# A change to a kernel

A Trainium2 kernel in raw Bass for eight cores. Each change is traced through the code before it is run; then its result is given, and at the end why.

## The inputs

From the reference program:

~~~python
kernel_name = 'mk_sandwich_d1_jaxref_1024_f8de48'
def setup_inputs(seed: int = 0):
    np.random.seed(seed)
    _w = jnp.asarray
    def _L0_attn_setup():
        import math
        import jax, jax.numpy as jnp
        import numpy as np
        NUM_HEAD = 16
        BLOCK_SIZE = 2048
        def get_slopes(n):
            def pow2(n):
                start = 2 ** (-2 ** (-(math.log2(n) - 3)))
                return [start * start ** i for i in range(n)]
            if math.log2(n).is_integer():
                return pow2(n)
            c = 2 ** math.floor(math.log2(n))
            return pow2(c) + get_slopes(2 * c)[0::2][:n - c]
        key = jax.random.key(seed)
        ks = jax.random.split(key, 5)
        B, T, C = (4, 2048, 1024)
        x = jax.random.normal(ks[0], (B, T, C), dtype=jnp.float32)
        Wq = 0.02 * jax.random.normal(ks[1], (C, C), dtype=jnp.float32)
        Wk = 0.02 * jax.random.normal(ks[2], (C, C), dtype=jnp.float32)
        Wv = 0.02 * jax.random.normal(ks[3], (C, C), dtype=jnp.float32)
        Wo = 0.02 * jax.random.normal(ks[4], (C, C), dtype=jnp.float32)
        return {'x': x, 'Wq': Wq, 'Wk': Wk, 'Wv': Wv, 'Wo': Wo}
    _L0_attn_in = _L0_attn_setup()
    def _L0_ffn_setup():
        import jax, jax.numpy as jnp
        import numpy as np
        E = 8
        TOP_K = 2
        LN_EPS = 1e-05
        def _layernorm(x, g, b):
            mu = jnp.mean(x, axis=-1, keepdims=True)
            var = jnp.var(x, axis=-1, keepdims=True)
            return (x - mu) * jax.lax.rsqrt(var + LN_EPS) * g + b
        key = jax.random.key(seed)
        ks = jax.random.split(key, 4)
        B, T, H, HF = (4, 2048, 1024, 2048)
        s_in = 1.0 / np.sqrt(H)
        s_hid = 1.0 / np.sqrt(HF)
        return {'x': jax.random.normal(ks[0], (B, T, H), dtype=jnp.float32), 'ln_g': jnp.ones((H,), dtype=jnp.float32), 'ln_b': jnp.zeros((H,), dtype=jnp.float32), 'rW': jax.random.normal(ks[1], (H, E), dtype=jnp.float32) * s_in, 'rb': jnp.zeros((E,), dtype=jnp.float32), 'W1': jax.random.normal(ks[2], (E, H, HF), dtype=jnp.float32) * s_in, 'b1': jnp.zeros((E, HF), dtype=jnp.float32), 'W2': jax.random.normal(ks[3], (E, HF, H), dtype=jnp.float32) * s_hid, 'b2': jnp.zeros((E, H), dtype=jnp.float32)}
    _L0_ffn_in = _L0_ffn_setup()
    _d = {
        "L0_attn_x": _L0_attn_in["x"],
        "L0_attn_Wq": _L0_attn_in["Wq"],
        "L0_attn_Wk": _L0_attn_in["Wk"],
        "L0_attn_Wv": _L0_attn_in["Wv"],
        "L0_attn_Wo": _L0_attn_in["Wo"],
        "L0_ffn_ln_g": _L0_ffn_in["ln_g"],
        "L0_ffn_ln_b": _L0_ffn_in["ln_b"],
        "L0_ffn_rW": _L0_ffn_in["rW"],
        "L0_ffn_rb": _L0_ffn_in["rb"],
        "L0_ffn_W1": _L0_ffn_in["W1"],
        "L0_ffn_b1": _L0_ffn_in["b1"],
        "L0_ffn_W2": _L0_ffn_in["W2"],
        "L0_ffn_b2": _L0_ffn_in["b2"],
    }
    _x0 = _d["L0_attn_x"]
    _d["L0_attn_x"] = jax.random.normal(jax.random.fold_in(jax.random.key(seed), 1), (8, 2048, 1024), dtype=_x0.dtype)
    del _x0
    return _d
~~~

## The kernel

This version passes the check below. Parts that the changes do not touch are left out, as marked.

~~~python
import math
import contextlib
import numpy as np
import concourse.bass as bass
import concourse.mybir as mybir
from concourse.bass_utils import run_bass_kernel_spmd
F32 = mybir.dt.float32
BF16 = mybir.dt.bfloat16
I32 = mybir.dt.int32
AF = mybir.ActivationFunctionType
ALU = mybir.AluOpType
AX = mybir.AxisListType.X
C = 1024
NH = 16
E = 8
HF = 2048
EPS = 1e-5
T = 2048
NC4 = 4
NPL = 23
BSZ = 256
TABR = 7 * 2048 + NPL * BSZ
SPARE = 256
KB = 1024
GRP = []
# ... lines 26 to 30 left out
NST = _f
NIT = NST + 2
NG = len(GRP)
STEP = [(g, kb) for g in range(NG) for kb in range(GRP[g][3])]
SUBW = [128, 256] + [512] * 6
PLN = 3
def _slopes(n):
    start = 2 ** (-(2 ** (-(math.log2(n) - 3))))
    return [start * start ** i for i in range(n)]
def _mask_counts():
    cnt, n = {}, 0
    for s, (g, kb) in enumerate(STEP):
        if kb >= 4 * GRP[g][0]:
            n += 1
            cnt[s] = n
    return cnt
class Plan:
# ... lines 48 to 94 left out
    def add(self, k):
        self.num[k] = len(self.unit)
        self.unit.append(k)
    def whole(self, it, k):
        self.add(k)
        npart = 4 if k[0] in "QKVO" else 1
        for i in range(npart):
            self.at[it].append((self.num[k], i, npart))
        self.end[it].append(self.num[k])
    def special(self, it, due):
        for d in sorted(due):
            if d[0] <= it:
                due.remove(d)
                kind, o = d[1]
                self.whole(it, d[1])
                if kind == "Z":
                    due.append([it + 3, ("R", o)])
                if kind == "R":
                    self.pos["e2"].setdefault(it + 2, []).append(o)
                    due.append([it + 3, ("P", o)])
                return
    def spread(self, c, p):
        o0 = 4 * (c - 1)
        t0 = 4 * (c + 1)
        if c == 0:
            return {0: [("V", t, 1) for t in range(4)] + [("X", 4)], 1: [("X", 5), ("V", 4, 0)],
                    2: [("X", 6), ("V", 4, 1)], 3: [("X", 7), ("V", 5, 0)], 4: [("V", 5, 1), ("V", 6, 0)],
                    5: [("V", 6, 1)], 6: [("V", 7, 0)], 7: [("V", 7, 1)]}[p]
        if c < 3:
            return {0: [("X", t0)],
                    1: [("X", t0 + 1), ("O", o0, 0), ("O", o0, 1)],
                    2: [("X", t0 + 2), ("V", t0, 0), ("V", t0, 1)],
# ... lines 127 to 131 left out
        if p in (1, 2, 4, 5):
            i = {1: 0, 2: 1, 4: 2, 5: 3}[p]
            return [("O", o0 + i, 0), ("O", o0 + i, 1)]
        return []
def build_core_program():
    nc = bass.Bass("TRN2", target_bir_lowering=False)
    def din(name, shape, dt):
        return nc.dram_tensor(name, shape, dt, kind="ExternalInput").ap()
    def dscr(name, shape, dt):
        return nc.dram_tensor(name, shape, dt, kind="Internal").ap()
# ... lines 142 to 145 left out
    wo_in = din("wo", [128, 8, 1024], F32)
    w1_in = din("w1", [E * 4 * 128, 4096], F32)
    w2_in = din("w2", [E * 4 * 128, 4096], F32)
    b1_in = din("b1h", [E * 128, 16], F32)
    b2_in = din("b2h", [E, C], F32)
# ... lines 151 to 156 left out
    y_out = nc.dram_tensor("y", [T, C], F32, kind="ExternalOutput").ap()
# ... lines 158 to 163 left out
    U = pl.unit
    N = pl.num
    MK = _mask_counts()
    slope = _slopes(NH)
    BLK = [p // 2 + (12 if p % 2 else 0) for p in range(NPL)]
    es = contextlib.ExitStack()
    with es:
        arena = es.enter_context(nc.sbuf_tensor("arena", [128, 208 * KB - 256], mybir.dt.uint8))
        base = nc.lookup_mloc(arena).addr
        def vt(name, shape, dt, off):
            return nc.alloc_sbuf_tensor_at(name, shape, dt, offset=base + off)
        WQ = vt("WQ", [128, 8192], BF16, 0)
        WK = vt("WK", [128, 8192], BF16, 16 * KB)
        WV = vt("WV", [128, 8192], BF16, 32 * KB)
        z1T = [vt("z1Ta", [128, 4096], BF16, 48 * KB), vt("z1Tb", [128, 4096], BF16, 56 * KB)]
        kT = vt("kT", [128, 16384], BF16, 64 * KB)
        VS = vt("VS", [128, 16384], BF16, 96 * KB)
        FS = vt("FS", [128, 1024], BF16, 128 * KB)
        WO = vt("WO", [128, 8192], BF16, 132 * KB)
# ... lines 183 to 187 left out
        zTr = vt("zTr", [128, 1024], BF16, 178 * KB)
        xr = vt("xr", [128, 1024], F32, 180 * KB)
        z1s = vt("z1s", [128, 1024], BF16, 184 * KB)
        at_ = [vt("at0", [128, 1024], F32, 186 * KB), vt("at1", [128, 1024], F32, 190 * KB)]
        xt_ = [vt("xt0", [128, 1024], F32, 194 * KB), vt("xt1", [128, 1024], F32, 198 * KB)]
        zt = vt("zt", [128, 1024], BF16, 202 * KB)
        CB = 204 * KB
        cst = vt("cstS", [128, 96], F32, CB)
        bfc = vt("bfcS", [128, 384], BF16, CB + 384)
        rwg = vt("rwg", [128, 64], BF16, CB + 1152)
        rwb = vt("rwb", [128, 64], BF16, CB + 1280)
        rbc = vt("rbc", [128, 8], F32, CB + 1408)
        rwf = vt("rwf", [128, 64], F32, CB + 1440)
        st1 = vt("st1", [128, 32], F32, CB + 1696)
        stO = vt("stO", [128, 64], F32, CB + 1824)
        rsc = vt("rsc", [128, 128], F32, CB + 2080)
        mrun = vt("mrun", [128, 8], BF16, CB + 2592)
        mcur = vt("mcur", [128, 32], BF16, CB + 2624)
        epsv = vt("epsv", [128, 2], F32, CB + 2688)
        posi = vt("posi", [128, 4], I32, CB + 2720)
        dat = vt("dat", [128, 8], F32, CB + 2752)
        xh = [vt("xh%d" % i, [128, 1024], F32, (148 + 4 * i) * KB) for i in range(4)]
        z1h = [vt("z1h%d" % i, [128, 1024], BF16, (132 + 2 * i) * KB) for i in range(5)]
        ta = [vt("ta%d" % i, [128, 1024], F32, (64 + 4 * i) * KB) for i in range(4)]
        tx = [vt("tx%d" % i, [128, 1024], F32, (80 + 4 * i) * KB) for i in range(4)]
        tz = [vt("tz%d" % i, [128, 1024], BF16, (96 + 2 * i) * KB) for i in range(4)]
        tzT = [vt("tzT%d" % i, [128, 1024], BF16, (104 + 2 * i) * KB) for i in range(4)]
        tst = vt("tst", [128, 128], F32, 112 * KB)
        trs = vt("trs", [128, 512], F32, 113 * KB)
        tpos = vt("tpos", [128, 8], I32, 115 * KB)
        tdat = vt("tdat", [128, 16], F32, 115 * KB + 64)
        xsc = vt("xsc", [128, 1024], F32, 116 * KB)
        W1s = [vt("W1a", [128, 16384], BF16, 0), vt("W1b", [128, 16384], BF16, 64 * KB)]
        W2s = [vt("W2a", [128, 16384], BF16, 32 * KB), vt("W2b", [128, 16384], BF16, 96 * KB)]
        yb = [vt("yb%d" % i, [128, 2048], F32, (132 + 8 * i) * KB) for i in range(2)]
        hT = vt("hT", [128, 4096], BF16, 148 * KB)
        b2s = [vt("b2a", [128, 1024], F32, 156 * KB), vt("b2b", [128, 1024], F32, 160 * KB)]
        zg = [vt("zg%d" % i, [128, 2048], BF16, (164 + 4 * i) * KB) for i in range(3)]
        zT = [vt("zTa", [128, 2048], BF16, 176 * KB), vt("zTb", [128, 2048], BF16, 180 * KB)]
        b1s = [vt("b1s%d" % i, [128, 16], F32, 186 * KB + 64 * i) for i in range(3)]
        lst = [vt("lst%d" % i, [128, 4], F32, 187 * KB + 32 * i) for i in range(6)]
        toki = [vt("toki%d" % i, [128, 2], I32, 188 * KB + 32 * i) for i in range(6)]
        idx = vt("idx", [128, 7 * NPL], I32, 189 * KB)
        fst = vt("fst", [128, 16 * 20], F32, 190 * KB)
        x1f = vt("x1f", [128, 16384], F32, 64 * KB)
        accf = vt("accf", [128, 16384], F32, 0)
# ... lines 234 to 244 left out
        PB = [es.enter_context(nc.psum_tensor("pb%d" % i, [128, 512], F32)) for i in range(8)]
        def pbf(i):
            return PB[i][:, :].bitcast(BF16)
        def ap(t, off, dims):
            a = t if isinstance(t, bass.AP) else t[:, :]
            return bass.AP(tensor=a.tensor, offset=a.offset + off, ap=[a.ap[0]] + dims)
        def sem(name):
            return es.enter_context(nc.semaphore(name))
        s_c, s_c2, s_small = sem("s_c"), sem("s_c2"), sem("s_small")
        s_init = sem("s_init")
        s_xh = [sem("s_xh%d" % i) for i in range(4)]
        s_x, s_st, s_rq, s_z1 = sem("s_x"), sem("s_st"), sem("s_rq"), sem("s_z1")
        s_wq, s_wk = [sem("s_wq%d" % i) for i in range(8)], [sem("s_wk%d" % i) for i in range(8)]
        s_wv, s_wo = [sem("s_wv0"), sem("s_wv1")], sem("s_wo")
        s_fu = sem("s_fu")
        s_f = [sem("s_f0"), sem("s_f1")]
        s_sc, s_ex, s_mk, s_pv = sem("s_sc"), sem("s_ex"), sem("s_mk"), sem("s_pv")
        s_dn, s_nm, s_rc, s_at = sem("s_dn"), sem("s_nm"), sem("s_rc"), sem("s_at")
        s_sa, s_r1, s_x1, s_sx, s_r2, s_u, s_z = (sem("s_sa"), sem("s_r1"), sem("s_x1"), sem("s_sx"), sem("s_r2"),
                                                  sem("s_u"), sem("s_z"))
        s_x0, s_x1s, s_us, s_zs = sem("s_x0"), sem("s_x1s"), sem("s_us"), sem("s_zs")
        s_m, s_d, s_e2, s_ps = sem("s_m"), sem("s_d"), sem("s_e2"), sem("s_ps")
        s_tab, s_ttab = [sem("s_tab0"), sem("s_tab1")], sem("s_ttab")
        s_dd = sem("s_dd")
        s_tx0 = [sem("s_tx0%d" % i) for i in range(4)]
        s_to, s_tsa, s_ta, s_tx, s_tsx, s_tr2, s_tu, s_tz_ = (sem("s_to"), sem("s_tsa"), sem("s_ta"), sem("s_tx"),
                                                             sem("s_tsx"), sem("s_tr2"), sem("s_tu"), sem("s_tz"))
        s_tzt, s_tze, s_trt, s_tlg, s_tm, s_td, s_te2, s_tp, s_tps = (
            sem("s_tzt"), sem("s_tze"), sem("s_trt"), sem("s_tlg"), sem("s_tm"), sem("s_td"), sem("s_te2"),
            sem("s_tp"), sem("s_tps"))
        s_idx = sem("s_idx")
        s_wf = [[sem("s_wf%d_%d" % (h, q)) for q in range(8)] for h in range(2)]
        s_ls = [sem("s_ls%d" % i) for i in range(6)]
        s_li = sem("s_li")
        s_zg = [sem("s_zg%d" % i) for i in range(3)]
        s_b1 = [sem("s_b1%d" % i) for i in range(3)]
        s_b2 = [sem("s_b20"), sem("s_b21")]
        s_t, s_te, s_h, s_ge, s_m2, s_ye, s_y, s_ad = (sem("s_t"), sem("s_te"), sem("s_h"), sem("s_ge"), sem("s_m2"),
                                                       sem("s_ye"), sem("s_y"), sem("s_ad"))
        s_x1l = [sem("s_x1l%d" % i) for i in range(4)]
        s_al = [sem("s_al%d" % i) for i in range(8)]
        s_fs, s_fr, s_fo, s_yo = sem("s_fs"), sem("s_fr"), sem("s_fo"), sem("s_yo")
        def evacuated(e, n):
            e.wait_ge(s_f[n % 2], n // 2 + 1)
        def off0(s):
            g, kb = STEP[s]
            return max(0, kb - 4 * GRP[g][0]) * 128
        block = es.enter_context(nc.Block())
        @block.sync
        def _(e):
            e.dma_start(out=xh[0][:, :], in_=x_in[0:128, :]).then_inc(s_xh[0], 16)
            e.dma_start(out=bfc[:, :], in_=bfc_in).then_inc(s_c, 16)
            e.dma_start(out=xh[1][:, :], in_=x_in[128:256, :]).then_inc(s_xh[1], 16)
            e.dma_start(out=FS[:, :], in_=f_in).then_inc(s_c2, 16)
            for t in range(2, 4):
                e.dma_start(out=xh[t][:, :], in_=x_in[t * 128:(t + 1) * 128, :]).then_inc(s_xh[t], 16)
            e.dma_start(out=cst[:, :], in_=cst_in).then_inc(s_c, 16)
            e.dma_start(out=rwf[:, :], in_=rw_in).then_inc(s_c2, 16)
            e.dma_start(out=xr[:, :], in_=x_in[512:640, :]).then_inc(s_x, 16)
            e.wait_ge(s_fu, N[("Q", 0, 1)] + 1)
            e.dma_start(out=tab, in_=tab0_in).then_inc(s_dd, 16)
            e.dma_start(out=zd[T:T + SPARE, :], in_=z0_in).then_inc(s_dd, 16)
            e.dma_start(out=accd[T:T + SPARE, :], in_=x_in[0:SPARE, :]).then_inc(s_dd, 16)
            for it in range(NIT + 6):
                for t in pl.pos["lns"].get(it + 4, []) if it else \
                        [t for k in range(5) for t in pl.pos["lns"].get(k, [])]:
                    e.wait_ge(s_z1, t)
                    e.dma_start(out=xr[:, :], in_=x_in[t * 128:(t + 1) * 128, :]).then_inc(s_x, 16)
                for o in pl.pos["sa"].get(it, []):
                    if o >= 2:
                        e.wait_ge(s_x1s, 16 * (o - 1))
                        e.wait_ge(s_u, o - 1)
                    e.dma_start(out=xt_[o % 2][:, :], in_=x_in[o * 128:(o + 1) * 128, :]).then_inc(s_x0, 16)
                for o in pl.pos["x1"].get(it - 1, []):
                    e.wait_ge(s_x1, o + 1)
                    e.dma_start(out=x1d[o * 128:(o + 1) * 128, :], in_=xt_[o % 2][:, :]).then_inc(s_x1s, 16)
                    e.wait_ge(s_x1s, 16 * (o + 1))
                for o in pl.pos["z"].get(it - 1, []):
                    e.wait_ge(s_u, o + 1)
                    e.dma_start(out=accd[o * 128:(o + 1) * 128, :], in_=at_[o % 2][:, :]).then_inc(s_us, 16)
                    e.wait_ge(s_z, o + 1)
                    e.dma_start(out=zd[o * 128:(o + 1) * 128, :], in_=zt[:, :]).then_inc(s_zs, 16)
                    e.wait_ge(s_us, 16 * (o + 1))
                    e.wait_ge(s_zs, 16 * (o + 1))
            e.wait_ge(s_sc, 2 * NST)
            for i in range(4):
                e.dma_start(out=tx[i][:, :], in_=x_in[(12 + i) * 128:(13 + i) * 128, :]).then_inc(s_tx0[i], 16)
            for i in range(4):
                o = 12 + i
                e.wait_ge(s_tx, i + 1)
                e.dma_start(out=x1d[o * 128:(o + 1) * 128, :], in_=tx[i][:, :]).then_inc(s_x1s, 16)
                e.wait_ge(s_tz_, i + 1)
                e.dma_start(out=zd[o * 128:(o + 1) * 128, :], in_=tz[i][:, :]).then_inc(s_zs, 16)
                e.wait_ge(s_tu, i + 1)
                e.dma_start(out=accd[o * 128:(o + 1) * 128, :], in_=ta[i][:, :]).then_inc(s_us, 16)
            e.wait_ge(s_x1s, 16 * 16)
            e.wait_ge(s_m2, 16 * 22)
            for k in range(4):
                e.dma_start(out=x1f[:, k * 4096:(k + 1) * 4096].rearrange("p (t c) -> p t c", t=4),
                            in_=x1d[k * 512:(k + 1) * 512, :].rearrange("(t p) c -> p t c", p=128)
                            ).then_inc(s_x1l[k], 16)
            e.wait_ge(s_m2, 16 * 23)
            e.wait_ge(s_ad, 32 * NPL)
            for k in range(8):
                e.dma_start(out=accf[:, k * 2048:(k + 1) * 2048].rearrange("p (t c) -> p t c", t=2),
                            in_=accd[k * 256:(k + 1) * 256, :].rearrange("(t p) c -> p t c", p=128)
                            ).then_inc(s_al[k], 16)
            for t in range(16):
                e.wait_ge(s_fo, t + 1)
                e.dma_start(out=y_out[t * 128:(t + 1) * 128, :], in_=accf[:, t * 1024:(t + 1) * 1024]
                            ).then_inc(s_yo, 16)
            e.wait_ge(s_yo, 16 * 16)
        @block.gpsimd
        def _(e):
            def wqk(dc):
                e.dma_start(out=WQ[:, dc * 1024:(dc + 1) * 1024], in_=wq_in[:, dc, :]).then_inc(s_wq[dc], 16)
                e.dma_start(out=WK[:, dc * 1024:(dc + 1) * 1024], in_=wk_in[:, dc, :]).then_inc(s_wk[dc], 16)
            last_w = e.to_reg(E * 512 - 1)
            last_b2 = e.to_reg(E - 1)
            wqk(0)
            for half in range(2):
                e.dma_start(out=WV[:, :].rearrange("p (cc d) -> p cc d", cc=8)[:, :, half * 512:(half + 1) * 512],
                            in_=wv_in[:, :, half * 512:(half + 1) * 512]).then_inc(s_wv[half], 16)
                if half == 0:
                    e.wait_ge(s_xh[3], 16)
                    wqk(1)
            for dc in range(2, 8):
                wqk(dc)
            for it in range(NIT + 6):
                if it == 10:
                    e.wait_ge(s_fu, N[("X", 4)] + 1)
                    e.dma_start(out=WO[:, :], in_=wo_in.rearrange("p cc d -> p (cc d)")).then_inc(s_wo, 16)
                for n in pl.end[it - 1] if 1 <= it <= NIT else []:
                    if U[n][0] == "P":
                        o = U[n][1]
                        if o == 0:
                            e.wait_ge(s_dd, 48)
                        e.wait_ge(s_ps, o + 1)
                        for k in range(2):
                            e.indirect_dma_start(
                                out=tab, out_offset=bass.IndirectOffsetOnAxis(
                                    posi[:, (o % 2) * 2 + k:(o % 2) * 2 + k + 1], 0),
                                in_=dat[:, (o % 2) * 4 + 2 * k:(o % 2) * 4 + 2 * k + 2], in_offset=None
                            ).then_inc(s_tab[o % 2], 16)
            e.wait_ge(s_fu, N[("K", 3, 7)] + 1)
            for q in range(4):
                e.dma_start(out=W1s[0][:, q * 4096:(q + 1) * 4096], in_=w1_in[q * 128:(q + 1) * 128, :]
                            ).then_inc(s_wf[0][q], 16)
            for q in range(4):
                e.dma_start(out=W2s[0][:, q * 4096:(q + 1) * 4096], in_=w2_in[q * 128:(q + 1) * 128, :]
                            ).then_inc(s_wf[0][4 + q], 16)
            e.wait_ge(s_tps, 1)
            for i in range(4):
                for k in range(2):
                    e.indirect_dma_start(
                        out=tab, out_offset=bass.IndirectOffsetOnAxis(tpos[:, k * 4 + i:k * 4 + i + 1], 0),
                        in_=tdat[:, (i * 2 + k) * 2:(i * 2 + k) * 2 + 2], in_offset=None).then_inc(s_ttab, 16)
            def list_gather(p):
                e.indirect_dma_start(out=lst[p % 6][:, :], out_offset=None, in_=tab4,
                                     in_offset=bass.IndirectOffsetOnAxis(idx[:, p:p + 1], 0)).then_inc(s_ls[p % 6], 16)
            def z_gather(p):
                e.wait_ge(s_li, p + 1)
                if p >= 3:
                    e.wait_ge(s_t, 2 * (p - 2))
                for i in range(2):
                    e.indirect_dma_start(out=zg[p % 3][:, i * 1024:(i + 1) * 1024], out_offset=None, in_=zd,
                                         in_offset=bass.IndirectOffsetOnAxis(toki[p % 6][:, i:i + 1], 0)).then_inc(s_zg[p % 3], 16)
            def b1_gather(p):
                if p >= 3:
                    e.wait_ge(s_ge, 16 * (p - 2))
                e.indirect_dma_start(out=b1s[p % 3][:, :], out_offset=None, in_=b1_in,
                                     in_offset=bass.IndirectOffsetOnAxis(idx[:, 6 * NPL + p:6 * NPL + p + 1], 0)).then_inc(s_b1[p % 3], 16)
            def b2_gather(p):
                if p >= 2:
                    e.wait_ge(s_y, p - 1)
                e.indirect_dma_start(out=b2s[p % 2][:, :], out_offset=None, in_=b2_in,
                                     in_offset=bass.IndirectOffsetOnAxis(idx[:, 5 * NPL + p:5 * NPL + p + 1], 0),
                                     bounds_check=last_b2, oob_is_err=False).then_inc(s_b2[p % 2], 16)
            def w_gather(p, q):
                h = p % 2
                if p >= 2:
                    if q < 4:
                        e.wait_ge(s_h, 16 * (p - 2) + 4 * (q + 1))
                    else:
                        e.wait_ge(s_m2, 16 * (p - 2) + 4 * (q - 3))
                src = w1_in if q < 4 else w2_in
                col = (1 + q % 4) * NPL + p
                dst = W1s[h] if q < 4 else W2s[h]
                e.indirect_dma_start(out=dst[:, (q % 4) * 4096:(q % 4 + 1) * 4096], out_offset=None, in_=src,
                                     in_offset=bass.IndirectOffsetOnAxis(idx[:, col:col + 1], 0),
                                     bounds_check=last_w, oob_is_err=False).then_inc(s_wf[h][q], 16)
            def y_scatter(p):
                e.wait_ge(s_y, p + 1)
                if p >= 1:
                    e.wait_ge(s_ad, 32 * p)
                for i in range(2):
                    e.indirect_dma_start(out=accd, out_offset=bass.IndirectOffsetOnAxis(toki[p % 6][:, i:i + 1], 0),
                                         in_=yb[p % 2][:, i * 1024:(i + 1) * 1024], in_offset=None,
                                         compute_op=ALU.add).then_inc(s_ad, 16)
# ... lines 444 to 453 left out
            z_gather(1)
            e.wait_ge(s_us, 16 * 16)
            e.wait_ge(s_x1s, 16 * 16)
            for q in range(8):
                w_gather(1, q)
# ... lines 459 to 477 left out
        def _(e):
            def unit_part(n, i, npart):
# ... lines 480 to 485 left out
                if kind == "X":
                    t = k[1]
                    e.wait_ge(s_z1, t + 1)
                    src = z1h[t] if t < 5 else z1s
                    for cc in range(8):
                        r = e.transpose(pbf(bk)[:, cc * 128:(cc + 1) * 128], src[:, cc * 128:(cc + 1) * 128], ident)
                elif kind in "QK":
                    c, dc = k[1], k[2]
                    W = WQ if kind == "Q" else WK
# ... lines 495 to 498 left out
                    for cc in range(lo, hi):
                        r = e.matmul(PB[bk][:, :], W[:, dc * 1024 + cc * 128:dc * 1024 + cc * 128 + 128],
                                     z1T[c % 2][:, cc * 512:(cc + 1) * 512], start=(cc == 0), stop=(cc == 7))
                elif kind == "V":
                    t, half = k[1], k[2]
                    c, j = t // 4, t % 4
# ... lines 505 to 507 left out
                    for cc in range(lo, hi):
                        r = e.matmul(PB[bk][:, :], z1T[c % 2][:, cc * 512 + j * 128:cc * 512 + j * 128 + 128],
                                     WV[:, cc * 1024 + half * 512:cc * 1024 + half * 512 + 512],
                                     start=(cc == 0), stop=(cc == 7))
                elif kind == "O":
                    o, half = k[1], k[2]
                    c, j = o // 4, o % 4
# ... lines 515 to 521 left out
                elif kind == "Z":
                    o = k[1]
                    e.wait_ge(s_z, o + 1)
                    for cc in range(8):
                        r = e.transpose(pbf(bk)[:, cc * 128:(cc + 1) * 128], zt[:, cc * 128:(cc + 1) * 128], ident)
# ... lines 527 to 541 left out
                if i == npart - 1:
                    r.then_inc(s_fu, 1)
            def scores(s):
                g, kb = STEP[s]
# ... lines 546 to 550 left out
                for hp in range(2):
# ... lines 552 to 554 left out
                    e.matmul(PB[2 * (s % 2) + hp][:, q0:512],
                             kT[r0:r0 + 64, p * 2048 + kb * 128:p * 2048 + kb * 128 + 128],
                             qT[g % 2][r0:r0 + 64, q0:512], start=True, stop=True,
                             tile_position=(r0, 0)).then_inc(s_sc, 1)
            def weighted(s):
                g, kb = STEP[s]
                c, p, f, kn = GRP[g]
                q0 = off0(s)
                if kb == 0 and g >= 1:
                    e.wait_ge(s_dn, g)
                    e.wait_ge(s_nm, g)
                if g == 0:
                    evacuated(e, N[("V", kb, 0)])
                if kb == 0 and c == 0 and p == 4:
                    for t in range(4):
                        evacuated(e, N[("V", t, 1)])
                if kb == 0 and c >= 1 and p == 0:
                    for t in range(4 * c, 4 * c + 4):
                        evacuated(e, N[("V", t, 0)])
# ... lines 574 to 592 left out
            for it in range(NIT):
                if it < NST:
                    scores(it)
                for (n, i, npart) in pl.at[it]:
# ... lines 597 to 601 left out
            def out_part(i, lo, hi):
                for cc in range(lo, hi):
                    for half in range(2):
                        r = e.matmul(PB[tbk[i][half]][:, :], aT[1][:, cc * 512 + i * 128:cc * 512 + i * 128 + 128],
                                     WO[:, cc * 1024 + half * 512:cc * 1024 + half * 512 + 512],
                                     start=(cc == 0), stop=(cc == 7))
                return r
            e.wait_ge(s_ex, 2 * NST)
            e.wait_ge(s_at, 31)
            out_part(0, 0, 7)
# ... lines 612 to 646 left out
                r = e.matmul(PB[3][:, i * 8:i * 8 + 8], cmask, mcur[:, i * 8:i * 8 + 8], start=False, stop=True)
            r.then_inc(s_tp, 1)
            def turn(p):
                e.wait_ge(s_zg[p % 3], 32 * (p // 3 + 1))
                for k in range(2):
                    if p >= 1:
                        e.wait_ge(s_te, 2 * (p - 1) + k + 1)
                    for j in range(4):
                        for i in range(2):
                            cc = 4 * k + j
                            r = e.transpose(pbf(6 + k)[:, j * 256 + i * 128:j * 256 + i * 128 + 128],
                                            zg[p % 3][:, i * 1024 + cc * 128:i * 1024 + cc * 128 + 128], ident)
                    r.then_inc(s_t, 1)
            e.wait_ge(s_tps, 1)
            turn(0)
            for p in range(NPL):
                h = p % 2
                e.wait_ge(s_te, 2 * (p + 1))
                for fc in range(16):
                    if fc % 4 == 0:
                        e.wait_ge(s_wf[h][fc // 4], 16 * (p // 2 + 1))
                    if 16 * p + fc >= 2:
                        e.wait_ge(s_ge, 16 * p + fc - 1)
                    for cc in range(8):
                        w0 = (fc // 4) * 4096 + cc * 512 + (fc % 4) * 128
                        r = e.matmul(PB[4 + fc % 2][:, 0:256], W1s[h][:, w0:w0 + 128],
                                     zT[h][:, cc * 256:(cc + 1) * 256], start=(cc == 0), stop=(cc == 7))
                    r.then_inc(s_h, 1)
                if p + 1 < NPL:
                    turn(p + 1)
                if p >= 1:
                    e.wait_ge(s_ye, 4 * p)
                for fc in range(16):
                    e.wait_ge(s_ge, 16 * p + fc + 1)
                    if fc % 4 == 0:
                        e.wait_ge(s_wf[h][4 + fc // 4], 16 * (p // 2 + 1))
                    for i in range(2):
                        for hs in range(2):
                            r = e.matmul(PB[2 * i + hs][:, :], hT[:, fc * 256 + i * 128:fc * 256 + i * 128 + 128],
                                         W2s[h][:, fc * 1024 + hs * 512:fc * 1024 + hs * 512 + 512],
                                         start=(fc == 0), stop=(fc == 15))
                    r.then_inc(s_m2, 1)
        @block.scalar
        def _(e):
            def rs(st, v, o):
                e.activation(st[:, o:o + 1], st[:, v:v + 1], AF.Ln, bias=epsv[:, 0:1], scale=1.0)
                e.drain()
                return e.activation(st[:, o + 1:o + 2], st[:, o:o + 1], AF.Exp, bias=0.0, scale=-0.5)
            def rs2(st, v, o):
                e.activation(st[:, o:o + 1], st[:, v:v + 1], AF.Ln, bias=epsv[:, 0:1], scale=1.0)
                e.drain()
                e.activation(st[:, o + 1:o + 2], st[:, o:o + 1], AF.Exp, bias=0.0, scale=-0.5)
                e.activation(st[:, o + 2:o + 3], st[:, o:o + 1], AF.Exp, bias=0.0, scale=-1.0)
                e.drain()
                e.activation(st[:, o + 3:o + 4], st[:, o + 2:o + 3], AF.Ln, bias=epsv[:, 1:2], scale=-EPS)
                e.drain()
                return e.activation(st[:, o + 4:o + 5], st[:, o + 3:o + 4], AF.Exp, bias=0.0, scale=-0.5)
            def ln_r(t):
                sp = st1[:, (t % 2) * 16:(t % 2) * 16 + 16]
                e.wait_ge(s_st, t + 1)
                rs(sp, 13, 14).then_inc(s_rq, 1)
# ... lines 708 to 710 left out
            for it in range(NIT + 20):
                if it < NST:
                    g, kb = STEP[it]
                    c, p, f, kn = GRP[g]
                    q0 = off0(it)
                    w = SUBW[p]
                    for hp in range(2):
                        h = 2 * p + hp
                        e.wait_ge(s_sc, 2 * it + hp + 1)
                        if it >= 4:
                            e.wait_ge(s_pv, it - 3)
# ... lines 722 to 727 left out
                for g in range(NG):
                    c, p, f, kn = GRP[g]
                    if f + kn + 1 == it:
                        e.wait_ge(s_pv, f + kn)
# ... lines 732 to 738 left out
                for n in pl.end[it] if it < NIT else []:
                    if U[n][0] == "O":
                        o, half = U[n][1], U[n][2]
                        e.wait_ge(s_fu, n + 1)
                        if o >= 2 and half == 0:
                            e.wait_ge(s_us, 16 * (o - 1))
                            e.wait_ge(s_z, o - 1)
                        e.copy(at_[o % 2][:, half * 512:(half + 1) * 512], PB[6 + n % 2][:, :]
                               ).then_inc(s_f[n % 2], 1)
                for t in pl.pos["lnr"].get(it, []):
# ... lines 749 to 759 left out
            def norm_in(i):
                st = tst[:, i * 32:i * 32 + 32]
                e.wait_ge(s_tsa, i + 1)
                rs(st, 13, 14)
                e.activation(st[:, 24:25], st[:, 12:13], AF.Copy, bias=0.0, scale=-1.0)
                e.drain()
                e.activation(st[:, 25:26], st[:, 24:25], AF.Copy, bias=0.0, scale=st[:, 15:16])
                e.drain()
                for half in range(2):
                    r = e.activation(ta[i][:, half * 512:(half + 1) * 512], PB[tbk[i][half]][:, :], AF.Identity,
                                     bias=st[:, 25:26], scale=st[:, 15:16])
                r.then_inc(s_ta, 1)
            def second(i):
                st = tst[:, i * 32:i * 32 + 32]
                e.wait_ge(s_tsx, i + 1)
                rs2(st, 17, 18).then_inc(s_tr2, 1)
            def evac_z(i):
                e.wait_ge(s_tzt, i + 1)
                e.copy(tzT[i][:, :], pbf(tbk[i][0])).then_inc(s_tze, 1)
            for j in range(7):
                if 0 <= j - 2 < 4:
                    evac_z(j - 2) if j - 2 < 0 else None
                if j < 4:
                    norm_in(j)
                if 0 <= j - 1 < 4:
                    second(j - 1)
                if 0 <= j - 2 < 4:
                    evac_z(j - 2)
            e.wait_ge(s_td, 1)
            e.activation(trs[:, 244:248], trs[:, 240:244], AF.Exp, bias=0.0, scale=1.0).then_inc(s_te2, 1)
            for p in range(NPL):
                e.wait_ge(s_b1[p % 3], 16 * (p // 3 + 1))
                if p >= 1:
                    e.wait_ge(s_m2, 16 * p)
                for fc in range(16):
                    e.wait_ge(s_h, 16 * p + fc + 1)
                    e.activation(hT[:, fc * 256:(fc + 1) * 256], PB[4 + fc % 2][:, 0:256], AF.Gelu,
                                 bias=b1s[p % 3][:, fc:fc + 1], scale=1.0).then_inc(s_ge, 1)
            for t in range(16):
                st = fst[:, t * 20:t * 20 + 20]
                e.wait_ge(s_fs, t + 1)
                rs(st, 13, 14)
                e.activation(st[:, 16:17], st[:, 12:13], AF.Copy, bias=0.0, scale=-1.0)
                e.drain()
                e.activation(st[:, 17:18], st[:, 16:17], AF.Copy, bias=0.0, scale=st[:, 15:16])
                e.drain()
                e.activation(accf[:, t * 1024:(t + 1) * 1024], accf[:, t * 1024:(t + 1) * 1024], AF.Identity,
                             bias=st[:, 17:18], scale=st[:, 15:16]).then_inc(s_fr, 1)
        @block.vector
        def _(e):
            def stats(st, so, do, b0, b1):
                e.bn_stats(st[:, so:so + 6], b0)
                e.bn_stats(st[:, so + 6:so + 12], b1)
                e.drain()
                return e.bn_aggr(st[:, do:do + 2], st[:, so:so + 12])
            def halves(b):
                return b[:, 0:512], b[:, 512:1024]
            def ln_s(t):
                sp = st1[:, (t % 2) * 16:(t % 2) * 16 + 16]
                xb = xh[t] if t < 4 else xr
                if t < 4:
                    e.wait_ge(s_xh[t], 16)
                else:
                    e.wait_ge(s_x, 16 * (t - 3))
                if t >= 2:
                    e.wait_ge(s_z1, t - 1)
                stats(sp, 0, 12, *halves(xb)).then_inc(s_st, 1)
            def ln_z(t):
                sp = st1[:, (t % 2) * 16:(t % 2) * 16 + 16]
                xb = xh[t] if t < 4 else xr
                zb = z1h[t] if t < 5 else z1s
                e.wait_ge(s_rq, t + 1)
                if t >= 6:
                    e.wait_ge(s_fu, N[("X", t - 1)] + 1)
                e.tensor_scalar(zb[:, :], xb[:, :], sp[:, 12:13], sp[:, 15:16], ALU.subtract, ALU.mult
                                ).then_inc(s_z1, 1)
            def top2(q, nt, logits, bc_rb, rel):
                def b3(off):
                    return ap(q, off, [[8, nt], [1, 8]])
                def col(off):
                    return ap(q, off, [[1, nt]])
                def spread(off):
                    return ap(q, off, [[1, nt], [0, 8]])
                rv = ap(rev, 0, [[0, nt], [1, 8]])
                s = 48 * nt
# ... lines 845 to 868 left out
            def picks(q, nt, tok, dt_):
                s = 48 * nt
                e.tensor_scalar(ap(q, s + 14 * nt, [[1, nt]]), ap(q, s + 13 * nt, [[1, nt]]), 1.0, None, ALU.add)
                e.drain()
                e.reciprocal(ap(q, s + 15 * nt, [[1, nt]]), ap(q, s + 14 * nt, [[1, nt]]))
                e.drain()
                e.tensor_copy(ap(dt_, 1, [[4, nt]]), ap(q, s + 15 * nt, [[1, nt]]))
                e.tensor_tensor(ap(dt_, 3, [[4, nt]]), ap(q, s + 15 * nt, [[1, nt]]), ap(q, s + 13 * nt, [[1, nt]]),
                                ALU.mult)
                e.tensor_copy(ap(dt_, 0, [[4, nt], [2, 2]]), ap(tok, 0, [[1, nt], [0, 2]]))
            def rows(q, nt, ranks, rel, pos):
                s = 48 * nt
                for k in range(2):
                    r = e.tensor_tensor(ap(q, (32 + 8 * k) * nt, [[8, nt], [1, 8]]), ranks,
                                        ap(q, (16 + 8 * k) * nt, [[8, nt], [1, 8]]), ALU.mult)
                if rel is not None:
                    r.then_inc(rel, 1)
                e.drain()
                e.reduce_sum(ap(q, s + 6 * nt, [[1, 2 * nt]]), ap(q, 32 * nt, [[8, 2 * nt], [1, 8]]), axis=AX)
                e.drain()
                return e.tensor_tensor(pos, ap(q, s + 6 * nt, [[1, 2 * nt]]), ap(q, s + 8 * nt, [[1, 2 * nt]]), ALU.add)
            def evac(n):
                k = U[n]
                kind = k[0]
                bk = 6 + n % 2
                e.wait_ge(s_fu, n + 1)
                if kind == "X":
                    t = k[1]
                    c, j = t // 4, t % 4
                    e.tensor_copy(ap(z1T[c % 2], j * 128, [[512, 8], [1, 128]]),
                                  pbf(bk).rearrange("p (cc t) -> p cc t", cc=8)).then_inc(s_f[n % 2], 1)
                elif kind == "Q":
                    c, dc = k[1], k[2]
                    e.tensor_copy(qT[(8 * c + dc) % 2][:, :], PB[bk][:, :]).then_inc(s_f[n % 2], 1)
                elif kind == "K":
                    c, dc = k[1], k[2]
                    e.tensor_copy(kT[:, dc * 2048 + c * 512:dc * 2048 + c * 512 + 512], PB[bk][:, :]
                                  ).then_inc(s_f[n % 2], 1)
                elif kind == "V":
                    t, half = k[1], k[2]
                    if n < pl.nhead:
                        e.wait_ge(s_c2, 32)
                    e.tensor_tensor(VS[:, t * 1024 + half * 512:t * 1024 + half * 512 + 512],
                                    PB[bk][:, :], FS[:, half * 512:half * 512 + 512], ALU.mult
                                    ).then_inc(s_f[n % 2], 1)
                elif kind == "C":
                    e.tensor_tensor(rbc[:, :], PB[bk][:, 0:8], rbrow, ALU.add).then_inc(s_f[n % 2], 1)
                elif kind == "Z":
# ... lines 917 to 955 left out
            for it in range(NIT + 20):
# ... lines 957 to 974 left out
                for o in pl.pos["sa"].get(it, []):
                    evacuated(e, N[("O", o, 0)])
                    evacuated(e, N[("O", o, 1)])
                    if o >= 2:
                        e.wait_ge(s_r2, o - 1)
                    stats(stO[:, (o % 2) * 32:(o % 2) * 32 + 32], 0, 12, *halves(at_[o % 2])).then_inc(s_sa, 1)
                for o in pl.pos["x1"].get(it, []):
                    st = stO[:, (o % 2) * 32:(o % 2) * 32 + 32]
# ... lines 983 to 986 left out
                    e.drain()
                    e.tensor_tensor(xt_[o % 2][:, :], at_[o % 2][:, :], xt_[o % 2][:, :], ALU.add).then_inc(s_x1, 1)
                    e.drain()
                for o in pl.pos["sx"].get(it, []):
                    stats(stO[:, (o % 2) * 32:(o % 2) * 32 + 32], 0, 16, *halves(xt_[o % 2])).then_inc(s_sx, 1)
                for o in pl.pos["u"].get(it, []):
                    st = stO[:, (o % 2) * 32:(o % 2) * 32 + 32]
                    e.wait_ge(s_r2, o + 1)
                    e.tensor_scalar(at_[o % 2][:, :], xt_[o % 2][:, :], st[:, 16:17], st[:, 19:20],
                                    ALU.subtract, ALU.mult).then_inc(s_u, 1)
                    e.drain()
                for o in pl.pos["z"].get(it, []):
                    st = stO[:, (o % 2) * 32:(o % 2) * 32 + 32]
                    if o >= 1:
                        e.wait_ge(s_fu, N[("Z", o - 1)] + 1)
                        e.wait_ge(s_zs, 16 * o)
                    e.tensor_scalar(zt[:, :], at_[o % 2][:, :], st[:, 22:23], None, ALU.mult).then_inc(s_z, 1)
                for g in range(NG):
                    c, p, f, kn = GRP[g]
                    if f + kn + 2 == it:
                        if p == 0 and c >= 2:
                            e.wait_ge(s_fu, N[("O", 4 * (c - 2) + 3, 1)] + 1)
                        if p < PLN:
                            e.wait_ge(s_dn, g + 1)
# ... lines 1011 to 1018 left out
            def t_stats(i):
                e.wait_ge(s_to, i + 1)
                stats(tst[:, i * 32:i * 32 + 32], 0, 12, PB[tbk[i][0]][:, :], PB[tbk[i][1]][:, :]).then_inc(s_tsa, 1)
            def t_x1(i):
                st = tst[:, i * 32:i * 32 + 32]
                e.wait_ge(s_ta, i + 1)
                e.wait_ge(s_tx0[i], 16)
                e.tensor_tensor(tx[i][:, :], ta[i][:, :], tx[i][:, :], ALU.add).then_inc(s_tx, 1)
                e.drain()
                stats(st, 0, 16, *halves(tx[i])).then_inc(s_tsx, 1)
            def t_z(i):
                st = tst[:, i * 32:i * 32 + 32]
                e.wait_ge(s_tr2, i + 1)
                e.tensor_scalar(ta[i][:, :], tx[i][:, :], st[:, 16:17], st[:, 19:20], ALU.subtract, ALU.mult
                                ).then_inc(s_tu, 1)
                e.drain()
                e.tensor_scalar(tz[i][:, :], ta[i][:, :], st[:, 22:23], None, ALU.mult).then_inc(s_tz_, 1)
# ... lines 1036 to 1100 left out
            def tokens(p):
                e.wait_ge(s_ls[p % 6], 16 * (p // 6 + 1))
                if p >= 6:
                    e.wait_ge(s_ad, 32 * (p - 5))
                e.tensor_copy(toki[p % 6][:, :], ap(lst[p % 6], 0, [[2, 2]])).then_inc(s_li, 1)
            def turned(p):
                for k in range(2):
                    e.wait_ge(s_t, 2 * p + k + 1)
                    for j in range(4):
                        cc = 4 * k + j
                        r = e.tensor_scalar(zT[p % 2][:, cc * 256:(cc + 1) * 256], pbf(6 + k)[:, j * 256:(j + 1) * 256],
                                            gcol[:, cc:cc + 1], bcol[:, cc:cc + 1], ALU.mult, ALU.add)
                    r.then_inc(s_te, 1)
# ... lines 1114 to 1116 left out
            for p in range(NPL):
# ... lines 1118 to 1123 left out
                for i in range(2):
                    for hs in range(2):
                        y0 = i * 1024 + hs * 512
                        e.tensor_tensor(yb[p % 2][:, y0:y0 + 512], PB[2 * i + hs][:, :],
                                        b2s[p % 2][:, hs * 512:(hs + 1) * 512], ALU.add).then_inc(s_ye, 1)
                e.drain()
                for i in range(2):
# ... lines 1131 to 1147 left out
def _host_consts():
    import ml_dtypes
    BF = ml_dtypes.bfloat16
# ... lines 1151 to 1171 left out
    def f32(a):
        return np.asarray(a, np.float32)
    def by_col(w):
        return np.ascontiguousarray(f32(w).reshape(8, 128, 8, 128).transpose(1, 2, 0, 3).reshape(128, 8, 1024))
    def by_row(w):
        return np.ascontiguousarray(f32(w).reshape(8, 128, 1024).transpose(1, 0, 2))
# ... lines 1178 to 1197 left out
~~~

## The check

Each version is built for the chip and then run in the instruction-level simulator with its race detector on. The run must end, and the outputs must be finite and agree with the reference within bounds. A version can fail by a data race, a semaphore race, a deadlock, NaN or inf, wrong values, a read of memory that it has not written, or a refusal by the build. The simulator fills memory that was never written with NaN and refuses most reads of bytes that still belong to an earlier tile. The race detector takes semaphore waits and drains, with what follows from them, as order. Queue order serves between TensorE's matmuls and transposes, except in the row-tile case below; on another engine it does not order a compute instruction's write after an earlier compute instruction's read, whatever the distance. It also counts as data races, when nothing orders them, two engines on one PSUM bank and 32-partition quadrant, reads included; two matmuls from different row tiles of one tiling mode into one bank and quadrant; and two Pool instructions in which different Q7 cores both read or both write the same 16 partitions, the cores being counted from each operand's start partition. A wait on an engine's compute instruction covers its earlier compute instructions. Most reads of SBUF or PSUM bytes last written under another tensor's name are refused, padding included.

## Change 1, to the kernel above

~~~diff
--- before.py
+++ after.py
@@ -209,7 +209,7 @@
         xh = [vt("xh%d" % i, [128, 1024], F32, (148 + 4 * i) * KB) for i in range(4)]
         z1h = [vt("z1h%d" % i, [128, 1024], BF16, (132 + 2 * i) * KB) for i in range(5)]
         ta = [vt("ta%d" % i, [128, 1024], F32, (64 + 4 * i) * KB) for i in range(4)]
-        tx = [vt("tx%d" % i, [128, 1024], F32, (80 + 4 * i) * KB) for i in range(4)]
+        tx = [xt_[0], xt_[1], xr, at_[1]]
         tz = [vt("tz%d" % i, [128, 1024], BF16, (96 + 2 * i) * KB) for i in range(4)]
         tzT = [vt("tzT%d" % i, [128, 1024], BF16, (104 + 2 * i) * KB) for i in range(4)]
         tst = vt("tst", [128, 128], F32, 112 * KB)
@@ -286,6 +286,7 @@
         s_fs, s_fr, s_fo, s_yo = sem("s_fs"), sem("s_fr"), sem("s_fo"), sem("s_yo")
         def evacuated(e, n):
             e.wait_ge(s_f[n % 2], n // 2 + 1)
+        HB = [4, 5, 4, 5, 0, 1, 2, 3, 4, 5, 0, 1, 2, 3, 4, 5]
         def off0(s):
             g, kb = STEP[s]
             return max(0, kb - 4 * GRP[g][0]) * 128
@@ -326,7 +327,11 @@
                     e.dma_start(out=zd[o * 128:(o + 1) * 128, :], in_=zt[:, :]).then_inc(s_zs, 16)
                     e.wait_ge(s_us, 16 * (o + 1))
                     e.wait_ge(s_zs, 16 * (o + 1))
-            e.wait_ge(s_sc, 2 * NST)
+            e.wait_ge(s_u, 12)
+            e.wait_ge(s_us, 16 * 12)
+            e.wait_ge(s_x1s, 16 * 12)
+            e.wait_ge(s_z, 12)
+            e.wait_ge(s_z1, 16)
             for i in range(4):
                 e.dma_start(out=tx[i][:, :], in_=x_in[(12 + i) * 128:(13 + i) * 128, :]).then_inc(s_tx0[i], 16)
             for i in range(4):
@@ -370,7 +375,28 @@
                     wqk(1)
             for dc in range(2, 8):
                 wqk(dc)
+            def first_w1(q):
+                e.dma_start(out=W1s[0][:, q * 4096:(q + 1) * 4096], in_=w1_in[q * 128:(q + 1) * 128, :]
+                            ).then_inc(s_wf[0][q], 16)
+            def first_w2(q):
+                e.dma_start(out=W2s[0][:, q * 4096:(q + 1) * 4096], in_=w2_in[q * 128:(q + 1) * 128, :]
+                            ).then_inc(s_wf[0][4 + q], 16)
+            it_c3 = GRP[24][2]
             for it in range(NIT + 6):
+                if it == it_c3 + 4:
+                    e.wait_ge(s_fu, N[("K", 3, 0)] + 1)
+                    e.wait_ge(s_fu, N[("V", 15, 1)] + 1)
+                    for q in range(3):
+                        first_w2(q)
+                if it == it_c3 + 16 * 2 + 4:
+                    e.wait_ge(s_fu, N[("K", 3, 3)] + 1)
+                    first_w1(0)
+                    first_w1(2)
+                if it == it_c3 + 16 * 6 + 4:
+                    e.wait_ge(s_fu, N[("K", 3, 7)] + 1)
+                    first_w1(1)
+                    first_w1(3)
+                    first_w2(3)
                 if it == 10:
                     e.wait_ge(s_fu, N[("X", 4)] + 1)
                     e.dma_start(out=WO[:, :], in_=wo_in.rearrange("p cc d -> p (cc d)")).then_inc(s_wo, 16)
@@ -386,13 +412,6 @@
                                     posi[:, (o % 2) * 2 + k:(o % 2) * 2 + k + 1], 0),
                                 in_=dat[:, (o % 2) * 4 + 2 * k:(o % 2) * 4 + 2 * k + 2], in_offset=None
                             ).then_inc(s_tab[o % 2], 16)
-            e.wait_ge(s_fu, N[("K", 3, 7)] + 1)
-            for q in range(4):
-                e.dma_start(out=W1s[0][:, q * 4096:(q + 1) * 4096], in_=w1_in[q * 128:(q + 1) * 128, :]
-                            ).then_inc(s_wf[0][q], 16)
-            for q in range(4):
-                e.dma_start(out=W2s[0][:, q * 4096:(q + 1) * 4096], in_=w2_in[q * 128:(q + 1) * 128, :]
-                            ).then_inc(s_wf[0][4 + q], 16)
             e.wait_ge(s_tps, 1)
             for i in range(4):
                 for k in range(2):
@@ -665,17 +684,22 @@
                 for fc in range(16):
                     if fc % 4 == 0:
                         e.wait_ge(s_wf[h][fc // 4], 16 * (p // 2 + 1))
-                    if 16 * p + fc >= 2:
+                    if fc in (2, 3):
                         e.wait_ge(s_ge, 16 * p + fc - 1)
+                    elif fc >= 8:
+                        e.wait_ge(s_ge, 16 * p + fc - 5)
+                    elif p >= 1 and fc < 2:
+                        e.wait_ge(s_ge, 16 * p - 1 + fc)
+                    elif p >= 1:
+                        e.wait_ge(s_ye, 4 * (p - 1) + fc - 3)
                     for cc in range(8):
                         w0 = (fc // 4) * 4096 + cc * 512 + (fc % 4) * 128
-                        r = e.matmul(PB[4 + fc % 2][:, 0:256], W1s[h][:, w0:w0 + 128],
+                        r = e.matmul(PB[HB[fc]][:, 0:256], W1s[h][:, w0:w0 + 128],
                                      zT[h][:, cc * 256:(cc + 1) * 256], start=(cc == 0), stop=(cc == 7))
                     r.then_inc(s_h, 1)
                 if p + 1 < NPL:
                     turn(p + 1)
-                if p >= 1:
-                    e.wait_ge(s_ye, 4 * p)
+                e.wait_ge(s_ge, 16 * p + 14)
                 for fc in range(16):
                     e.wait_ge(s_ge, 16 * p + fc + 1)
                     if fc % 4 == 0:
@@ -793,7 +817,7 @@
                     e.wait_ge(s_m2, 16 * p)
                 for fc in range(16):
                     e.wait_ge(s_h, 16 * p + fc + 1)
-                    e.activation(hT[:, fc * 256:(fc + 1) * 256], PB[4 + fc % 2][:, 0:256], AF.Gelu,
+                    e.activation(hT[:, fc * 256:(fc + 1) * 256], PB[HB[fc]][:, 0:256], AF.Gelu,
                                  bias=b1s[p % 3][:, fc:fc + 1], scale=1.0).then_inc(s_ge, 1)
             for t in range(16):
                 st = fst[:, t * 20:t * 20 + 20]
~~~

### Trace

1. Hunks, in order.
 - `tx = [xt_[0], xt_[1], xr, at_[1]]`: the tail's x tiles move from 80–96 KB to 194, 198, 180 and 190 KB.
 - `HB`: a bank table for the W1 outputs.
 - Sync: `s_sc` wait removed. Waits on `s_u`, `s_us`, `s_x1s`, `s_z` and `s_z1` added before the `tx` loads.
 - Pool: `first_w1`/`first_w2` are issued inside the `it` loop. The block after the loop, with its wait on K(3,7), is removed.
 - PE: the W1 loop uses `PB[HB[fc]]` with new waits, and `s_ye, 4 * p` is replaced by `s_ge, 16 * p + 14`.
 - ScalarE: the Gelu reads `PB[HB[fc]]`.

2. Are the four new homes free when sync loads them? The last user of `xt_[0]`/`xt_[1]` is o=10/11. `x1` writes them, `sx` and `u` read them, and the x1d DMA reads them. `s_u >= 12` covers the vector accesses and `s_x1s >= 192` covers the DMAs. `at_[1]` is read by `z` (`s_z >= 12`) and by the accd DMA (`s_us >= 192`). `xr` is last read by `ln_z(15)`, the 16th `s_z1`. That increment also needs every earlier `xr` load to have landed. `O` units in the loop stop at o=11, because the tail handles 12..15, so nothing writes `at_[1]` again. The removed `s_sc` wait protected kT at 80–96 KB, which sync no longer writes. The loads are clean, and the handles are the same objects, so the names agree.

3. First weights. `W2s[0]` spans 32–64 KB in 8 KB quarters: q=0,1 lie over WV, q=2 over z1Ta, q=3 over z1Tb. q 0..2 wait for K(3,0) and V(15,1). Chunk 3 uses `z1T[1]`, so z1Ta's last readers are the chunk 2 units. Pair 7 of chunk 2 has to be projected before its attention, while K(3,0) serves the chunk after it. q=3 waits for K(3,7). `W1s[0]` q=0 covers WQ dc 0..3 (2 KB each) and q=2 covers WK dc 0..3, behind K(3,3). q=1 and q=3 come behind K(3,7). The placement of Q before K is in lines left out, and the old wait on K(3,7) leaned on the same order. Each `s_wf[0][q]` still gets exactly one 16. Casting f32 to bf16 is legal from Pool.

4. Can Pool's earlier blocking close a cycle? At `it_c3 + 36` it waits for K(3,3), needed by pair 3, whose scores begin near `it_c3 + 48`. PE would depend on Pool only through vector waiting on `s_tab` before reusing `posi`, which alternates by o%2. Two P units of one parity lie more than those 12 iterations apart, since `special` spaces each o through Z, R and P with one O unit pair per p. The same holds at 100 against 112. No cycle appears in the printed lines.

5. Bank reuse, trip p=0. fc 0,1 write banks 4,5 with no wait, as before. fc 2 waits `s_ge >= 1` (fc 0 read) and fc 3 waits 2. fc 4..7 write banks 0..3 with no wait. Their previous readers are the tail's vector and scalar work. PE has passed `s_tps >= 1` and `s_te >= 2` (from `turned(0)`) by then, and routing needed the `tzT` evacuations, which follow `norm_in` on ScalarE. fc 8 waits 3 (bank 4, fc 2), fc 9 waits 4, fc 10 waits 5 (bank 0, fc 4), fc 13 waits 8 (bank 3, fc 7), fc 14 waits 9 (fc 8), and fc 15 waits 10 (fc 9). All match.

6. Middle trip p=5. fc 0 waits 79, which is fc 14 of p=4, and fc 1 waits 80. fc 4 waits `s_ye >= 17`, the first add of p=4, reading bank 0. fc 7 waits 20, bank 3, so the removed `s_ye, 4 * p` = 20 is already met. Before W2, `s_ge >= 94` covers fc 10..13, the last readers of banks 0..3. For p=22, fc 4 waits 85 and W2 waits 366, by the same arithmetic. No two engines meet on one bank there.

7. Does the earlier `s_ye` wait deadlock? It needs the adds of p-1, which need `s_m2 >= 16 * p`, already issued by PE. The printed z and w gather waits ask at most for PE work before that point. The Pool steady loop is left out, but no printed wait points forward.

8. Who overwrites the new homes afterwards? `fst` at 190 KB lies on `tx[3]`, and is used only after `accf` is loaded, which sync issues behind `s_x1s, 16 * 16`. The `xt_` range has no printed FFN tenant. `xr` at 180–184 KB coincides exactly with `zTb`, `[128, 2048]` BF16 at 180 KB. `zT[1]` is first written by vector in `turned(1)`.

9. Question: is `turned(1)` ordered after the DMA `out=x1d[...], in_=tx[i]` for i=2, which reads `xr`? That DMA's completion is visible only in `s_x1s`, and the full 256 is needed to be sure. `turned(1)` waits `s_t >= 3`. PE's `turn(1)` waits `s_zg[1] >= 32`. That comes from `z_gather(1)` on Pool, and Pool prints `z_gather(1)` first and only afterwards `e.wait_ge(s_us, 16 * 16)` and `e.wait_ge(s_x1s, 16 * 16)`. These waits guard `w_gather(1)`, which overwrites 64 KB upward, where `tx` and `ta` used to sit together. They come too late for `zTb`.

10. Other routes to the same order. PE's W1 work for p=0 needs `s_wf[0]`, `s_te` and `s_ge`, and none carries `s_x1s`. Sync issues the three tail stores per i waiting only on `s_tx`, `s_tz_` and `s_tu`, and waits for `s_x1s` after all of them. A complete `s_zs` proves the zd stores, not the x1d store. The Trainium skill's DMA page says completion is not FIFO per issuing engine and that only the full 16 means all data landed. Vector's own reads of `xr` in `t_x1(2)` and `t_z(2)` are ordered through `s_tps` and `s_t`, but not the DMA's read. Lines 444–453 and 1036–1123 are partly left out. A wait on `s_x1s` in them would make the printed Pool wait redundant, and the old layout needed none.

11. Weighing. Bank arithmetic, weight prefetch and the loads into the new tiles all close. What stays open is the write of `zT[1]` at 180 KB by `turned(1)` against the x1d store still reading `tx[2]` = `xr`, with no printed semaphore between them. In time the store should be long finished, so values would be right, but the detector goes by order. The forecast is a data race report, with the unseen lines as the chief doubt.

Verdict before the run: it fails with a data race (chance of passing: 30 in 100).

### Result

The version passed the check.

## Why change 1 passed

A near version failed with a data race:

~~~text
RaceCondition: Single-core race (core 0)
WRITE(idx_139) without proper synchronization with prior op READ(at0_65) that updates s_x1s to 256, but this WRITE only waited on s_x1s >= 192. The prior op is SDMA packets on HWDGE queue of SP (qSPDynamicHW) engines 0,1,2,3,4,5,6,7,8,9,10,11,12,13,14,15 (#84 on engine 0).
Prior Instruction I-349 :  SP DMACopy out=[dt.float32@x1d_set+1966080:[[1024, 128], [1, 1024]]] in=[dt.float32@at0_65_set:[[1024, 128], [1, 1024]]] queue=qSPDynamicHW mode=Copy oob_is_err=True cce_op=AluOpType.bypass single_packet=False ant_dge_precooked=True  update:S[s_x1s]+=16
[cut]
~~~

From that version to this one (the hunks that bear on the fault; 3 others are left out):

~~~diff
--- before.py
+++ after.py
@@ -210,5 +210,5 @@
         z1h = [vt("z1h%d" % i, [128, 1024], BF16, (132 + 2 * i) * KB) for i in range(5)]
         ta = [vt("ta%d" % i, [128, 1024], F32, (64 + 4 * i) * KB) for i in range(4)]
-        tx = [xt_[0], xt_[1], xr, at_[0]]
+        tx = [xt_[0], xt_[1], xr, at_[1]]
         tz = [vt("tz%d" % i, [128, 1024], BF16, (96 + 2 * i) * KB) for i in range(4)]
         tzT = [vt("tzT%d" % i, [128, 1024], BF16, (104 + 2 * i) * KB) for i in range(4)]
~~~

The riskiest point is the late x1d stores, which still read the borrowed tiles when the FFN reuses their bytes. The near version put `tx[3]` in `at_[0]`, at 186–190 KB, the same range as `b1s`, `lst`, `toki` and `idx`. `idx` begins at 189 KB. The message names the read of `at0_65` into x1d at offset 1966080 = 15 × 128 × 1024, so o=15. It also says that the write of `idx_139` had only `s_x1s >= 192` behind it, which is the twelve earlier stores.

`tx = [xt_[0], xt_[1], xr, at_[1]]` moves that tile to 190–194 KB. `idx` takes 644 bytes and ends below 190 KB. The only printed tenant there is `fst`, used after the accf loads, which sync issues behind `e.wait_ge(s_x1s, 16 * 16)`.

`xr` shares 180–184 KB with `zTb`. Its order likely comes through `z_gather(1)`, which reads zd and so must follow every zd store. The last zd store is issued on the same SP queue after all the x1d stores, also over 128 partitions. The Trainium skill's DMA page says that when a later descriptor on one engine and queue completes, the earlier one has finished reading.

The bank edits also hold, for example fc 10 waiting for `s_ge` of 16p + 5. The printed message does not concern them.

On a chip. No chip run of this version is shown, and a pass in the simulator leaves that open.

The trace in hindsight. The forecast was wrong. Steps 9 and 10 failed: "A complete `s_zs` proves the zd stores, not the x1d store." Completion not being FIFO was taken to cover this pair. The skill's caution concerns a later DMA on fewer engines, and writes that may land late. Here both stores have 128 partitions, hence 16 engines each, and the hazard is only the earlier store's read of `xr`. The same page guarantees that read finished once the later descriptor completes.

The printed code shows the x1d store issued before the zd store for each i. It also shows `z_gather` reading zd, which the passing kernel must already order after all zd stores. From there `s_zg[1]`, `turn(1)` and `s_t` lead to `turned(1)`.

Step 8 cleared `fst` correctly but did not check `idx` at 189 KB, the neighbour just below `at_[1]`. The recounted bank waits of steps 5 and 6 are right.

To carry over. When a tile that a DMA store still reads is moved over bytes reused later, list every tenant of its range. Then check whether a later store on the same queue and engines, already waited for, proves that the read finished.
